# A change to a kernel

A Trainium2 kernel in Tile for eight cores. Each change is traced through the code before it is run; then its result is given, and at the end why.

## The inputs

From the reference program:

~~~python
kernel_name = 'mk_adaln_ffn_d1_seqx_r2_428bd9'
~~~

The reference program's inputs, by name, type and shape, before any split over the cores:

~~~text
x: bfloat16 [32, 128, 2048]
cond_128: bfloat16 [32, 128]
L0_cond_W0: bfloat16 [128, 128]
L0_cond_b0: bfloat16 [128]
L0_cond_W1: bfloat16 [128, 128]
L0_cond_b1: bfloat16 [128]
L0_cond_W2: bfloat16 [128, 8]
L0_cond_b2: bfloat16 [8]
L0_cond_weight: bfloat16 [8, 128, 128, 1]
L0_cond_bias_k: bfloat16 [8, 128]
L0_ffn_W_base: bfloat16 [2048, 2048]
L0_ffn_b_base: bfloat16 [2048]
L0_ffn_W_router: bfloat16 [8, 2048]
L0_ffn_b_router: bfloat16 [8]
L0_ffn_lora_A: bfloat16 [8, 2048, 16]
L0_ffn_lora_B: bfloat16 [8, 16, 2048]
~~~

## The kernel

This version passes the check below.

~~~python
import concourse.bass as bass
import concourse.tile as tile
from concourse import mybir
from concourse.libnrt import PhysicalAddress, logical_to_physical_core_id, get_dma_mask_from_physical
BF = mybir.dt.bfloat16
F32 = mybir.dt.float32
ALU = mybir.AluOpType
ACT = mybir.ActivationFunctionType
AX = mybir.AxisListType
ET = mybir.EngineType
RANKS = [list(range(8))]
S8 = ("core_a", "core_b", "hbm")
def input_shard_spec():
    return {
        "x": (S8, None, None),
        "cond_128": (S8, None),
        "L0_ffn_W_base": (None, S8),
        "L0_ffn_W_router": (None, S8),
        "L0_ffn_lora_A": (None, S8, None),
    }
def kernel(tc, ins, outs):
    nc = tc.nc
    out = outs[0]
    x = ins["x"]
    W = ins["L0_ffn_W_base"]
    NB, P, D = 4, 128, 2048
    NK = 16
    NL = 136
    DEP = mybir.DependencyInfo(mybir.DependencyClass.Sync, mybir.DependencyReason.DATA)
    from contextlib import ExitStack
    es = ExitStack()
    cst = es.enter_context(tc.sbuf_pool(name="cst", bufs=1))
    big = es.enter_context(tc.sbuf_pool(name="big", bufs=1))
    wrk = es.enter_context(tc.sbuf_pool(name="wrk", bufs=2))
    wrk1 = es.enter_context(tc.sbuf_pool(name="wrk1", bufs=1))
    pacc = es.enter_context(tc.psum_pool(name="pacc", bufs=4))
    py = es.enter_context(tc.psum_pool(name="py", bufs=2))
    pl = es.enter_context(tc.psum_pool(name="pl", bufs=1))
    ms = ExitStack()
    ms.enter_context(tc.manual_schedule())
    ident = cst.tile([P, P], BF, name="ident")
    zc = cst.tile([P, 1], F32, name="zc")
    nc.vector.memset(zc[:], 0.0)
    b2r = cst.tile([P, 8], BF, name="b2r")
    nc.vector.memset(b2r[:], 0.0)
    ones4 = cst.tile([P, NB], BF, name="ones4")
    nc.vector.memset(ones4[:], 1.0)
    one0 = cst.tile([P, P], BF, name="one0")
    nc.vector.memset(one0[:], 0.0)
    nc.vector.memset(one0[0:1, :], 1.0)
    condT = cst.tile([P, NB], BF, name="condT")
    w0 = cst.tile([P, P], BF, name="w0")
    b0 = cst.tile([P, 1], BF, name="b0")
    w1 = cst.tile([P, P], BF, name="w1")
    b1 = cst.tile([P, 1], BF, name="b1")
    w2 = cst.tile([P, 8], BF, name="w2")
    bks = cst.tile([P, P], BF, name="bks")
    br = cst.tile([P, 8], BF, name="br")
    wk = cst.tile([P, 8, P], BF, name="wk")
    wr = cst.tile([8, 256], BF, name="wr")
    lb = cst.tile([P, D], BF, name="lb")
    bb = cst.tile([P, D], BF, name="bb")
    wn_all = big.tile([P, 16, 256], BF, name="wn_all")
    wn = [wn_all[:, a0:a0 + n, :] for a0, n in ((0, 2), (2, 2), (4, 4), (8, 4), (12, 4))]
    xb = [big.tile([P, D], BF, name=f"x{b}") for b in range(NB)]
    WID = (256, 256 + NL, 512, 512, 512)
    OFF = (0, 256, 512, 1024, 1536)
    send_all = big.tile([P, 2 * sum(WID)], BF, name="send_all")
    send = [send_all[:, 2 * sum(WID[:i]):2 * sum(WID[:i + 1])].rearrange("p (k c) -> p k c", k=2) for i in range(5)]
    WT = [big.tile([P, NK, 256 if i == 1 else w], BF, name=f"WT{i}") for i, w in enumerate(WID)]
    WTr = big.tile([P, NK, NL], BF, name="WTr")
    send1 = send_all[:, 2 * WID[0]:2 * WID[0] + 2 * WID[1]]
    send[1] = send1[:, 0:512].rearrange("p (k c) -> p k c", k=2)
    sendr = send1[:, 512:].rearrange("p (k c) -> p k c", k=2)
    def load_wn(i):
        n = 128 * (2, 2, 4, 4, 4)[i]
        return nc.sync.dma_start(out=wn[i], in_=W[OFF[i]:OFF[i] + n, :].rearrange("(a p) d -> p a d", p=P))
    nc.gpsimd.dma_start(out=b1[:], in_=ins["L0_cond_b1"][:].rearrange("(p o) -> p o", o=1))
    nc.gpsimd.dma_start(out=w2[:], in_=ins["L0_cond_W2"][:, :])
    nc.gpsimd.dma_start(out=b2r[0:1, :], in_=ins["L0_cond_b2"][:].rearrange("(o k) -> o k", o=1))
    nc.sync.dma_start(out=condT[:], in_=ins["cond_128"][:, :].rearrange("b e -> e b"), allow_slow_non_contiguous=True)
    nc.sync.dma_start(out=w0[:], in_=ins["L0_cond_W0"][:, :])
    nc.sync.dma_start(out=b0[:], in_=ins["L0_cond_b0"][:].rearrange("(p o) -> p o", o=1))
    nc.sync.dma_start(out=w1[:], in_=ins["L0_cond_W1"][:, :])
    load_wn(0)
    nc.sync.dma_start(out=wk[:], in_=ins["L0_cond_weight"][:, :, :, :].rearrange("k o i u -> (k o i u)").rearrange("(p l i) -> p l i", p=P, l=8))
    bbr = cst.tile([P, D], BF, name="bbr")
    nc.vector.memset(bbr[:], 0.0)
    nc.sync.dma_start(out=bbr[0:1, :], in_=ins["L0_ffn_b_base"][:].rearrange("(o k) -> o k", o=1))
    nc.sync.dma_start(out=xb[0][:], in_=x[0, :, :])
    nc.sync.dma_start(
        out=bks[:],
        in_=ins["L0_cond_bias_k"][:, :].unsqueeze(1).to_broadcast([8, 16, P]),
    )
    load_wn(1)
    nc.sync.dma_start(out=wr[:], in_=ins["L0_ffn_W_router"][:, :])
    cc_stack = ExitStack()
    NSLOT = 5
    st = big.tile([P, NSLOT, 7, 512], BF, name="st")
    cc = cc_stack.enter_context(tc.collective(replica_groups=RANKS, shared_outs=[t[:] for t in WT] + [WTr[:], st[:]], sems=30))
    nc.gpsimd.memset(ident[:], 0.0)
    nc.gpsimd.affine_select(out=ident[:], in_=ident[:], compare_op=ALU.not_equal, fill=1.0, base=0, pattern=[[-1, P]], channel_multiplier=1)
    body(tc, nc, ins, out, locals())
    ms.close()
    es.close()
def body(tc, nc, ins, out, env):
    from types import SimpleNamespace
    e = SimpleNamespace(**env)
    NB, P, D, NK, NL = e.NB, e.P, e.D, e.NK, e.NL
    cst, big, wrk, pacc, py, pl = e.cst, e.big, e.wrk, e.pacc, e.py, e.pl
    ident, wn, send, WT, xb, WID, OFF = e.ident, e.wn, e.send, e.WT, e.xb, e.WID, e.OFF
    one0, zc = e.one0, e.zc
    gd = cst.tile([P, 1], F32, name="gd")
    nc.scalar.activation(gd[:], zc[:], ACT.Gelu)
    ones8 = cst.tile([P, 8], F32, name="ones8")
    nc.vector.memset(ones8[:], 1.0)
    invk = cst.tile([P, 8], F32, name="invk")
    for k in range(8):
        nc.vector.memset(invk[:, k:k + 1], 1.0 / (k + 1))
    def transpose_piece(i, evac):
        n = (2, 2, 4, 4, 4)[i]
        last = None
        pt = pacc.tile([P, 2, 512], BF, tag="acc", name="pt")
        for kk in range(2):
            for a in range(n):
                nc.tensor.transpose(pt[:, kk, a * P:(a + 1) * P], wn[i][:, a, kk * P:(kk + 1) * P], ident[:])
        dst = send[i][:, :, 0:n * P]
        if evac == "dve":
            last = nc.vector.tensor_copy(out=dst, in_=pt[:, :, 0:n * P])
        else:
            last = nc.scalar.copy(dst, pt[:, :, 0:n * P])
        return last
    cc_state = {}
    def held(dma, on):
        tc.add_manual_dep(dma.ins, on.ins.name, e.DEP, reason="keep the queue free for the gather")
    b0f = cst.tile([P, 1], F32, name="b0f")
    nc.vector.tensor_copy(out=b0f[:], in_=e.b0[:])
    b1f = cst.tile([P, 1], F32, name="b1f")
    nc.vector.tensor_copy(out=b1f[:], in_=e.b1[:])
    pwm = py.tile([P, P], F32, tag="py", name="pwm")
    def warm(n):
        for _ in range(n):
            nc.tensor.matmul(pwm[:], lhsT=one0[:], rhs=one0[:], start=True, stop=True)
    warm(18)
    p1 = pl.tile([P, NB], F32, tag="lr", name="p1")
    nc.tensor.matmul(p1[:], lhsT=e.w0[:], rhs=e.condT[:], start=True, stop=True)
    h1 = cst.tile([P, NB], BF, name="h1")
    nc.scalar.activation(h1[:], p1[:], ACT.Gelu, bias=b0f[:])
    warm(4)
    p2 = pl.tile([P, NB], F32, tag="rt", name="p2")
    nc.tensor.matmul(p2[:], lhsT=e.w1[:], rhs=h1[:], start=True, stop=True)
    h2 = cst.tile([P, NB], BF, name="h2")
    nc.scalar.activation(h2[:], p2[:], ACT.Gelu, bias=b1f[:])
    w2x = cst.tile([P, 8, 16], BF, name="w2x")
    nc.vector.tensor_copy(out=w2x[:], in_=e.w2[:].unsqueeze(2).to_broadcast([P, 8, 16]))
    b2x = cst.tile([P, 8, 16], BF, name="b2x")
    nc.vector.tensor_copy(out=b2x[:], in_=e.b2r[:].unsqueeze(2).to_broadcast([P, 8, 16]))
    p3 = pl.tile([P, NB, 9], F32, tag="lr", name="p3")
    for b in range(NB):
        nc.tensor.matmul(p3[:, b, 0:8], lhsT=h2[:, b:b + 1].to_broadcast([P, P]), rhs=e.w2[:], start=True, stop=False)
        nc.tensor.matmul(p3[:, b, 0:8], lhsT=one0[:], rhs=e.b2r[:], start=False, stop=True)
    nc.tensor.matmul(p3[:, :, 8], lhsT=w2x[:].rearrange("p k s -> p (k s)"), rhs=h2[:], start=True, stop=False)
    nc.tensor.matmul(p3[:, :, 8], lhsT=b2x[:].rearrange("p k s -> p (k s)"), rhs=e.ones4[:], start=False, stop=True)
    mx = cst.tile([P, NB], F32, name="mx")
    nc.vector.tensor_reduce(out=mx[:], in_=p3[:, :, 0:8], axis=AX.X, op=ALU.max)
    z = cst.tile([P, NB, 9], F32, name="z")
    nc.vector.tensor_tensor(out=z[:], in0=p3[:], in1=mx[:].unsqueeze(2).to_broadcast([P, NB, 9]), op=ALU.subtract)
    m16 = cst.tile([P, 16], F32, name="m16")
    nc.vector.tensor_reduce(out=m16[:], in_=ident[:].rearrange("p (k s) -> p s k", k=8), axis=AX.X, op=ALU.add)
    ev0 = transpose_piece(0, "dve")
    pbs = []
    for q in range(2):
        pbs.append((pacc, py)[q].tile([P, 512], F32, tag=("acc", "py")[q], name="pb"))
        nc.tensor.matmul(pbs[q][:], lhsT=one0[:], rhs=e.bbr[:, q * 512:(q + 1) * 512], start=True, stop=True)
    ex = cst.tile([P, NB, 9], F32, name="ex")
    nc.scalar.activation(ex[:], z[:], ACT.Exp)
    for q in range(2):
        nc.scalar.copy(e.bb[:, q * 512:(q + 1) * 512], pbs[q][:])
    am = cst.tile([P, NB, 16], BF, name="am")
    amop = nc.vector.tensor_tensor(
        out=am[:], in0=ex[:, :, 8:9].to_broadcast([P, NB, 16]),
        in1=m16[:].unsqueeze(1).to_broadcast([P, NB, 16]), op=ALU.mult,
    )
    ssum = cst.tile([P, NB], F32, name="ssum")
    nc.vector.tensor_reduce(out=ssum[:], in_=ex[:, :, 0:8], axis=AX.X, op=ALU.add)
    rs = cst.tile([P, NB], F32, name="rs")
    nc.vector.reciprocal(rs[:], ssum[:])
    pagg = pacc.tile([P, 8, NB, 16], F32, tag="acc", name="pagg")
    for l in range(8):
        nc.tensor.matmul(pagg[:, l, :, :].rearrange("p b s -> p (b s)"), lhsT=e.wk[:, l, :], rhs=am[:].rearrange("p b s -> p (b s)"), start=True, stop=True)
    pb2 = pl.tile([P, 512], F32, tag="rt", name="pb2")
    nc.tensor.matmul(pb2[:], lhsT=one0[:], rhs=e.bbr[:, 1024:1536], start=True, stop=True)
    pab = pacc.tile([P, NB, P], F32, tag="acc", name="pab")
    for b in range(NB):
        nc.tensor.matmul(pab[:, b, :], lhsT=am[:, b, 0:1].to_broadcast([P, P]), rhs=e.bks[:], start=True, stop=True)
    agg = [cst.tile([P, P], BF, name=f"agg{b}") for b in range(NB)]
    agop = []
    aggb = [cst.tile([P, P], BF, name=f"aggb{b}") for b in range(NB)]
    for b in range(NB):
        agop.append(nc.vector.tensor_scalar(
            out=agg[b][:].rearrange("p (s l) -> p s l", l=8), in0=pagg[:, :, b, :].rearrange("p l s -> p s l"),
            scalar1=rs[:, b:b + 1], scalar2=None, op0=ALU.mult,
        ))
        nc.scalar.activation(aggb[b][:], pab[:, b, :], ACT.Copy, scale=rs[:, b:b + 1])
    for h in range(2):
        x1dma = nc.sync.dma_start(out=xb[1][:, h * 1024:(h + 1) * 1024], in_=e.x[1, :, h * 1024:(h + 1) * 1024])
        held(x1dma, agop[0])
    nc.sync.dma_start(out=xb[2][:], in_=e.x[2, :, :])
    for kk in range(2):
        nc.sync.dma_start(
            out=e.sendr[:, kk, 0:128].rearrange("p (e r) -> p e r", e=8),
            in_=ins["L0_ffn_lora_A"][:, kk * P:(kk + 1) * P, :].rearrange("e p r -> p e r"),
        )
    yT = [big.tile([P, NK, P], BF, name=f"yT{b}") for b in range(NB)]
    def y_group(b, g, act=False, pool=None):
        pk = (pool or py).tile([P, 4, P], F32, tag=(("rt" if pool is pl else "acc") if pool else "py"), name="pk")
        for q in range(4):
            k = 4 * g + q
            if act:
                nc.tensor.matmul(pk[:, q, :], lhsT=one0[:], rhs=aggb[b][:], start=True, stop=False)
            nc.tensor.matmul(pk[:, q, :], lhsT=xb[b][:, k * P:(k + 1) * P], rhs=agg[b][:], start=not act, stop=True)
        dst = yT[b][:, 4 * g:4 * g + 4, :]
        if act:
            nc.scalar.copy(dst, pk[:])
        else:
            nc.vector.tensor_tensor(out=dst, in0=pk[:], in1=aggb[b][:].unsqueeze(1).to_broadcast([P, 4, P]), op=ALU.add)
    def ys(b, at):
        return {k: (lambda g=g: y_group(b, g)) for k, g in at.items()}
    def add_residual(b, c0, c1, acc):
        return nc.vector.tensor_tensor(out=xb[b][:, c0:c1], in0=acc, in1=xb[b][:, c0:c1], op=ALU.add)
    def add_bias(b):
        nc.gpsimd.tensor_tensor(out=xb[b][:], in0=xb[b][:], in1=e.bb[:], op=ALU.add)
    def main_first(b, at={}):
        acc = pacc.tile([P, 512], F32, tag="acc", name="acc")
        for k in range(NK):
            if k in at:
                at[k]()
            nc.tensor.matmul(acc[:, 0:256], lhsT=yT[b][:, k, :], rhs=WT[0][:, k, :], start=(k == 0), stop=(k == NK - 1))
        return acc
    cc = e.cc
    posted = {}
    HALF = 8
    def chip_of(arm):
        rank = arm.logical % 8
        phys = [logical_to_physical_core_id(arm.logical - rank + r) for r in range(8)]
        return rank, phys
    def send_to(phys, rank, to, dst, src, sem, local, arm):
        cross = (1 << 16) - 1
        for r in range(8):
            cross &= get_dma_mask_from_physical(phys[rank], phys[r])
        mask = get_dma_mask_from_physical(phys[rank], phys[to])
        if mask != cross:
            mask &= ~cross
        assert bin(mask).count("1") == HALF
        pa = PhysicalAddress.from_phys(phys[to])
        cc.remote_dma(dst, src, remote_sem=sem, pid=pa.pnc, routing_id=pa.rid, dma_engine_mask=mask, local_sem=local)
        if local is cc.sems[13]:
            posted[arm.logical] = posted.get(arm.logical, 0) + HALF
    LOCAL = nc.gpsimd.remote_dma_broadcast_local_sem_inc
    def spread(i, local, k0=0, k1=2):
        inc = cc.remote_dma_broadcast_einops(
            WT[i][:].rearrange("p (r k) c -> p r k c", r=8)[:, :, k0:k1, :].rearrange("p r k c -> p r (k c)"),
            send[i][:, k0:k1, :].rearrange("p k c -> p (k c)"),
            remote_sem=cc.sems[i], repeat="R p f -> S p R f", local_sem=local,
        )
        assert inc == 16
    def gather_router():
        inc = cc.remote_dma_broadcast_einops(
            e.WTr[:].rearrange("p (r k) c -> p r (k c)", r=8), e.sendr.rearrange("p k c -> p (k c)"),
            remote_sem=cc.sems[29], repeat="R p f -> S p R f", local_sem=cc.sems[15],
        )
        cc.wait_inc(cc.sems[29], inc, acquire=[e.WTr[:]])
    def gather_arm(arm, i, via, k0=0, k1=2):
        rank, phys = chip_of(arm)
        local = cc.sems[13]
        halfway = e.st[:, i - 3, 0, 0:256]
        if rank == 0:
            for q, f in enumerate(via):
                if k0 == 0:
                    c = (q % 2) * 256
                    send_to(phys, 0, f, halfway, send[i][:, q // 2, c:c + 256], cc.sems[8 + i], local, arm)
            return
        spread(i, local, k0, k1)
        posted[arm.logical] = posted.get(arm.logical, 0) + LOCAL
        if rank in via and k1 == 2:
            q = via.index(rank)
            c = (q % 2) * 256
            cc.wait_inc(cc.sems[8 + i], HALF, acquire=[halfway])
            for j in range(8):
                send_to(phys, rank, (rank + j) % 8, WT[i][:, q // 2, c:c + 256], halfway, cc.sems[i], local, arm)
    def gathered(i, via=(), parts=1):
        cc.wait_inc(cc.sems[i], (7 * 2 * parts + len(via) * HALF) if via else 16, acquire=[WT[i][:]])
    def gather(i):
        spread(i, cc.sems[14 + i])
        gathered(i)
    whT = cst.tile([P, NB, P], BF, name="whT")
    def sparsemax(b, plr):
        zz = wrk.tile([P, 8], F32, name="zz")
        nc.vector.tensor_tensor(out=zz[:], in0=plr[:, 128:136], in1=e.br[:], op=ALU.add)
        so = wrk.tile([P, 8], F32, name="so")
        nc.vector.max(so[:], zz[:])
        cs = wrk.tile([P, 8], F32, name="cs")
        nc.vector.tensor_tensor_scan(cs[:], ones8[:], so[:], -1.0, ALU.mult, ALU.add)
        nc.vector.tensor_tensor(out=cs[:], in0=cs[:], in1=invk[:], op=ALU.mult)
        tau = wrk.tile([P, 1], F32, name="tau")
        nc.vector.tensor_reduce(out=tau[:], in_=cs[:], axis=AX.X, op=ALU.max)
        nc.vector.tensor_scalar(out=zz[:], in0=zz[:], scalar1=tau[:], scalar2=0.0, op0=ALU.subtract, op1=ALU.max)
        wh = wrk.tile([P, 8, 16], BF, name="wh")
        nc.vector.tensor_tensor(
            out=wh[:], in0=plr[:, 0:128].rearrange("p (e r) -> p e r", e=8),
            in1=zz[:].unsqueeze(2).to_broadcast([P, 8, 16]), op=ALU.mult,
        )
        return wh
    def wht(b, wh):
        pw = py.tile([P, P], BF, tag="py", name="pw")
        nc.tensor.transpose(pw[:], wh[:].rearrange("p e r -> p (e r)"), ident[:])
        nc.scalar.copy(whT[:, b, :], pw[:])
    def finish_first(b, acc):
        nc.tensor.matmul(acc[:, 256:512], lhsT=whT[:, b, :], rhs=e.lb[:, 256:512], start=False, stop=True)
        nc.tensor.matmul(acc[:, 0:256], lhsT=whT[:, b, :], rhs=e.lb[:, 0:256], start=True, stop=True)
        add_residual(b, 0, 512, acc[:])
    def finish_low(b):
        pf = py.tile([P, 256], F32, tag="py", name="pf")
        nc.tensor.matmul(pf[:], lhsT=whT[:, b, :], rhs=e.lb[:, 0:256], start=True, stop=True)
        add_residual(b, 0, 256, pf[:])
    def sent(i):
        cc.wait_inc(
            cc.sems[14 + i], nc.gpsimd.remote_dma_broadcast_local_sem_inc * (2 if i == 1 else 1),
            acquire_for_writing=[send[i]] + ([e.sendr] if i == 1 else []), block_collective=True,
        )
    HK = NK // 2
    tx = big.tile([P, HK, 512], BF, name="tx")
    tA = [
        WT[0][:].rearrange("p k c -> p (k c)").rearrange("p (k c) -> p k c", k=HK),
        tx[:],
        WT[3][:, 0:HK, :],
        e.wn_all[:].rearrange("p a c -> p (a c)").rearrange("p (k c) -> p k c", k=HK),
    ]
    quarters = WT[2][:].rearrange("p k c -> p (k c)").rearrange("p (q k c) -> p q k c", q=4, k=HK)
    tB = [quarters[:, q] for q in range(4)]
    lbd = {"A": e.bbr[:, 0:512], "B": e.bbr[:, 512:768]}
    def sub(dst, a, b):
        nc.vector.tensor_tensor(out=dst, in0=a, in1=b, op=ALU.subtract)
    class Cols:
        def __init__(self, o0, w, n0, n1, t, name):
            self.o0, self.w, self.t = o0, w, t
            self.b11, self.b21 = n0[:, 0:HK, :], n0[:, HK:NK, :]
            self.b12, self.b22 = n1[:, 0:HK, :], n1[:, HK:NK, :]
            self.lbd = lbd[name]
        def combine(self, i):
            t = self.t
            if i == 0:
                sub(t[0], self.b12, self.b11)
            elif i == 1:
                sub(t[1], self.b22, t[0])
            elif i == 2:
                sub(t[2], self.b22, self.b12)
            else:
                sub(t[3], self.b21, t[1])
        def combine_lora(self):
            sub(self.lbd, e.lb[:, self.o0:self.o0 + self.w], e.lb[:, self.o0 + self.w:self.o0 + 2 * self.w])
    class Rows:
        def __init__(self, ba, bc):
            self.ba, self.bc = ba, bc
            self.a11, self.a12 = yT[ba][:, 0:HK, :], yT[ba][:, HK:NK, :]
            self.a21, self.a22 = yT[bc][:, 0:HK, :], yT[bc][:, HK:NK, :]
            s1, s2, s4 = [big.tile([P, HK, P], BF, name=f"s{i}{ba}") for i in (1, 2, 4)]
            self.s = [s1[:], s2[:], self.a21, s4[:]]
        def combine(self, *which):
            s = self.s
            for i in which:
                if i == 0:
                    nc.vector.tensor_tensor(out=s[0], in0=self.a21, in1=self.a22, op=ALU.add)
                else:
                    sub(s[i], *((s[0], self.a11), (self.a11, self.a21), (self.a12, s[1]))[i - 1])
    class Super:
        def __init__(self, rows, cols, name):
            self.r, self.c, self.w = rows, cols, cols.w
            self.tag = name
            self.bank = {}
            self.hooks = {}
            self.ahead = False
        def prod(self, i, lhs, rhs, lora=None):
            w = self.w
            acc = pacc.tile([P, 512], F32, tag="acc", name="acc")
            self.bank[i] = acc[:, 0:w]
            for k in range(HK):
                for f in self.hooks.pop((i, k), ()):
                    f()
                nc.tensor.matmul(acc[:, 0:w], lhsT=lhs[:, k, :], rhs=rhs[:, k, :], start=(k == 0), stop=(lora is None and k == HK - 1))
            if lora is not None:
                nc.tensor.matmul(acc[:, 0:w], lhsT=whT[:, lora[0], :], rhs=lora[1], start=False, stop=True)
        def tmp(self, name):
            if name == "u":
                return wrk.tile([P, self.w], F32, name="u" + self.tag)[:]
            t = (e.wrk1 if name in ("t12", "t22") else wrk).tile([P, 512], F32, name=name)
            return t[:, 0:self.w]
        def cut(self, row, col):
            o0 = self.c.o0 + col * self.w
            return ((self.r.ba, self.r.bc)[row], o0, o0 + self.w)
        def xs(self, row, col):
            b, o0, o1 = self.cut(row, col)
            return xb[b][:, o0:o1]
        def lb(self, col):
            o0 = self.c.o0 + col * self.w
            return e.lb[:, o0:o0 + self.w]
        def add(self, dst, a, b):
            nc.vector.tensor_tensor(out=dst, in0=a, in1=b, op=ALU.add)
        def p1(self):
            self.prod(1, self.r.a11, self.c.b11)
            self.u = self.tmp("u")
            nc.scalar.copy(self.u, self.bank[1])
            self.t11 = self.tmp("t11")
            self.add(self.t11, self.u, self.xs(0, 0))
        def p2(self):
            self.prod(2, self.r.a12, self.c.b21, (self.r.ba, self.lb(0)))
            self.add(self.xs(0, 0), self.bank[2], self.t11)
        def p6(self):
            self.prod(6, self.r.s[1], self.c.t[1])
            self.add(self.u, self.bank[6], self.u)
            self.add(self.xs(0, 1) if self.ahead else self.t12, self.t12, self.u)
        def p5(self):
            self.prod(5, self.r.s[0], self.c.t[0])
            if self.ahead:
                self.add(self.t12, self.bank[5], self.t12)
            else:
                self.t12 = self.tmp("t12")
                self.add(self.t12, self.bank[5], self.xs(0, 1))
            self.t22 = self.tmp("t22")
            self.add(self.t22, self.bank[5], self.xs(1, 1))
        def p7(self):
            self.prod(7, self.r.s[2], self.c.t[2], (self.r.bc, self.lb(1)))
            self.add(self.u, self.bank[7], self.u)
            self.add(self.xs(1, 1), self.t22, self.u)
            self.add(self.u, self.u, self.xs(1, 0))
        def p4(self):
            self.prod(4, self.r.a22, self.c.t[3], (self.r.bc, self.c.lbd))
            self.add(self.xs(1, 0), self.bank[4], self.u)
        def p3_first(self):
            self.ahead = True
            self.prod(3, self.r.s[3], self.c.b22, (self.r.ba, self.lb(1)))
            self.t12 = self.tmp("t12")
            self.add(self.t12, self.bank[3], self.xs(0, 1))
        def p3(self):
            self.prod(3, self.r.s[3], self.c.b22, (self.r.ba, self.lb(1)))
            self.add(self.xs(0, 1), self.bank[3], self.t12)
    accs = {}
    whs = {}
    def main_second(b, tag, at={}, wide=True, after=False):
        acc = pacc.tile([P, 512], F32, tag="acc", name="acc") if wide else None
        plr = pl.tile([P, NL], F32, tag=tag, name="plr")
        def wide_step(k):
            nc.tensor.matmul(acc[:, 256:512], lhsT=yT[b][:, k, :], rhs=WT[1][:, k, :], start=(k == 0), stop=False)
        def router_step(k):
            nc.tensor.matmul(plr[:], lhsT=yT[b][:, k, :], rhs=e.WTr[:, k, :], start=(k == 0), stop=(k == NK - 1))
        for k in range(2 * NK if after else NK):
            if k in at:
                at[k]()
            if wide and k < NK:
                wide_step(k)
            if not after:
                router_step(k)
            elif k >= NK:
                router_step(k - NK)
        accs[b] = acc
        whs[b] = sparsemax(b, plr)
    def main_last(b):
        acc = pacc.tile([P, 512], F32, tag="acc", name="acc")
        for k in range(NK):
            nc.tensor.matmul(acc[:, 0:256], lhsT=yT[b][:, k, :], rhs=WT[1][:, k, 0:256], start=(k == 0), stop=False)
        nc.tensor.matmul(acc[:, 0:256], lhsT=whT[:, b, :], rhs=e.lb[:, 256:512], start=False, stop=True)
        add_residual(b, 256, 512, acc[:, 0:256])
    def first(b, at={}):
        acc = main_first(b, at)
        return add_residual(b, 0, 256, acc[:, 0:256])
    def lora_steps(b, k0, k1):
        return {k0: lambda: wht(b, whs[b]), k1: lambda: finish_first(b, accs[b]) if accs[b] is not None else finish_low(b)}
    def plan_of(cuts):
        plan = []
        unit = at = 0
        for cut in cuts:
            w = cut[2] - cut[1]
            if at + w > 512:
                unit, at = unit + 1, 0
            plan.append((*cut, unit, at, at + w))
            at += w
            if at == 512:
                unit, at = unit + 1, 0
        return plan
    VIA = ((1, 2, 4, 5), (3, 6, 7, 1))
    def exchange(plan, i0, i1, local, between={}):
        st = e.st
        seen = {}
        arrive = []
        for _, _, _, u, s0, _ in plan:
            at = (u % e.NSLOT, sum(1 for v, c in seen if v == u and c < s0))
            seen[(u, s0)] = at
            arrive.append(at)
        order = sorted(set(arrive))
        arrive = [cc.sems[19 + order.index(at)] for at in arrive]
        credit = [cc.sems[5 + v % e.NSLOT] for v in range(plan[-1][3] + 1)]
        units = plan[-1][3] + 1
        closes = {c[3]: i for i, c in enumerate(plan)}
        for arm in tc.SwitchCoreId([ET.Pool, ET.SP], n=128):
            rank = arm.logical % 8
            base = arm.logical - rank
            phys0 = logical_to_physical_core_id(base)
            p0 = PhysicalAddress.from_phys(phys0)
            peers = [logical_to_physical_core_id(base + r) for r in range(1, 8)]
            bits = [bin(get_dma_mask_from_physical(ph, phys0)).count("1") for ph in peers]
            sent = posted.get(arm.logical, 0)
            def give(v):
                for r in range(1, 8):
                    pa = PhysicalAddress.from_phys(peers[r - 1])
                    mask = get_dma_mask_from_physical(phys0, peers[r - 1])
                    cc.remote_sem_update(
                        credit[v], pid=pa.pnc, routing_id=pa.rid, dma_engine_mask=mask & -mask,
                        release=[st[:, v % e.NSLOT, r - 1, :]], local_sem=local,
                    )
                return 7
            for i, (b, o0, o1, u, s0, s1) in enumerate(plan):
                if not i0 <= i < i1:
                    continue
                slot = u % e.NSLOT
                if rank == 0:
                    nc.sync.dma_start(out=out[b, :, o0:o1], in_=xb[b][:, o0:o1])
                    cc.wait_inc(arrive[i], sum(bits), acquire=[st[:, slot, :, s0:s1]])
                    nc.sync.dma_start(
                        out=out[:, :, o0:o1].rearrange("(r b) t o -> b t r o", b=NB)[b, :, 1:8, :],
                        in_=st[:, slot, :, s0:s1],
                    )
                    if i1 == len(plan):
                        for v in (range(u + 1) if i == i0 else [u]):
                            if i >= closes[v] and v + e.NSLOT < units:
                                sent += give(v)
                else:
                    if s0 == 0 and u >= e.NSLOT:
                        cc.wait_inc(credit[u - e.NSLOT], 1, block_collective=True)
                    cc.remote_dma(
                        st[:, slot, rank - 1, s0:s1], xb[b][:, o0:o1], remote_sem=arrive[i],
                        pid=p0.pnc, routing_id=p0.rid,
                        dma_engine_mask=get_dma_mask_from_physical(peers[rank - 1], phys0),
                        local_sem=local,
                    )
                    sent += bits[rank - 1]
                if i in between:
                    piece, kk = between[i]
                    posted[arm.logical] = sent
                    gather_arm(arm, piece, VIA[piece - 3], kk, kk + 1)
                    sent = posted[arm.logical]
            if i1 < len(plan):
                posted[arm.logical] = sent
            if i1 == len(plan):
                cc.wait_inc(local, sent, block_collective=True)
    gather(0)
    nc.gpsimd.dma_start(out=e.br[:], in_=ins["L0_ffn_b_router"][:].rearrange("(o k) -> o k", o=1).to_broadcast([P, 8]))
    y_group(0, 0)
    y_group(0, 1)
    y_group(0, 2, False, pacc)
    y_group(0, 3, False, pacc)
    nc.scalar.copy(e.bb[:, 1024:1536], pb2[:])
    ev1 = transpose_piece(1, "act")
    def router_columns():
        pwr = pl.tile([P, 2, 8], BF, tag="rt", name="pwr")
        for kk in range(2):
            nc.tensor.transpose(pwr[:, kk, :], e.wr[:, kk * P:(kk + 1) * P], ident[0:8, 0:8])
        nc.scalar.copy(e.sendr[:, :, 128:136], pwr[:])
    acc0 = main_first(0, ys(1, {14: 0, 15: 1}))
    router_columns()
    pb = pacc.tile([P, 512], F32, tag="acc", name="pb")
    nc.tensor.matmul(pb[:], lhsT=one0[:], rhs=e.bbr[:, 1536:2048], start=True, stop=True)
    nc.scalar.copy(e.bb[:, 1536:2048], pb[:])
    y_group(1, 2)
    y_group(1, 3, False, pacc)
    r0 = add_residual(0, 0, 256, acc0[:, 0:256])
    held(e.load_wn(2), r0)
    nc.sync.dma_start(out=xb[3][:], in_=e.x[3, :, :])
    e.load_wn(3)
    nc.sync.dma_start(out=e.lb[:], in_=ins["L0_ffn_lora_B"][:, :, :].rearrange("e r o -> (e r) o"))
    gather(1)
    gather_router()
    add_bias(0)
    first(1, {**ys(2, {10: 0, 13: 1})})
    add_bias(1)
    first(2, ys(2, {0: 2, 4: 3}))
    r01, r23 = Rows(0, 1), Rows(2, 3)
    cA = Cols(512, 512, WT[2][:], WT[3][:], tA, "A")
    cB = Cols(1536, 256, WT[4][:, :, 0:256], WT[4][:, :, 256:512], tB, "B")
    A01, A23, B01, B23 = Super(r01, cA, "A"), Super(r23, cA, "A"), Super(r01, cB, "B"), Super(r23, cB, "B")
    tail = ((1, 1), (1, 0), (0, 1))
    plan = plan_of(
        [(1, 0, 512), (3, 0, 512), (0, 0, 256), (2, 0, 256)]
        + [t.cut(0, 0) for t in (A01, A23)]
        + [A01.cut(*rc) for rc in ((0, 1), (1, 1), (1, 0))] + [A23.cut(*rc) for rc in tail]
        + [t.cut(*rc) for t in (B01, B23) for rc in ((0, 0), *tail)]
        + [(0, 256, 512), (2, 256, 512)]
    )
    ev2 = []
    main_second(1, "lr", {12: lambda: ev2.append(transpose_piece(2, "act")), **ys(3, {24: 0, 27: 1, 31: 3}), 30: lambda: y_group(3, 2, False, pl)}, after=True)
    held(e.load_wn(4), ev2[0])
    gather(2)
    transpose_piece(3, "act")
    for arm in tc.SwitchCoreId([ET.Pool], n=128):
        gather_arm(arm, 3, VIA[0], 0, 1)
    add_bias(2)
    first(3)
    main_second(0, "rt", lora_steps(1, 4, 12), wide=False)
    exchange(plan, 0, 1, cc.sems[13], {0: (3, 1)})
    gathered(3, VIA[0], 2)
    add_bias(3)
    r01.combine(0, 1, 3)
    r23.combine(0)
    main_second(3, "lr", lora_steps(0, 11, 14))
    transpose_piece(4, "act")
    main_second(2, "rt", wide=False)
    A01.hooks = {(1, k): [f] for k, f in lora_steps(3, 5, 7).items()}
    A01.p1()
    r01.combine(2)
    r23.combine(1, 3)
    cA.combine_lora()
    cB.combine_lora()
    cA.combine(0)
    A23.hooks = {(1, k): [f] for k, f in lora_steps(2, 3, 5).items()}
    A23.p1()
    exchange(plan, 1, 4, cc.sems[13], {2: (4, 0), 3: (4, 1)})
    gathered(4, VIA[1], 2)
    A01.p2()
    cA.combine(1)
    A23.p2()
    cA.combine(2)
    cA.combine(3)
    A01.p3_first()
    A01.p5()
    A01.p6()
    A01.p7()
    A01.p4()
    r23.combine(2)
    A23.p5()
    A23.p6()
    A23.p7()
    cB.combine(0)
    A23.p4()
    cB.combine(1)
    A23.p3()
    cB.combine(2)
    cB.combine(3)
    for t in (B01, B23):
        t.p1()
        t.p2()
        t.p5()
        t.p6()
        t.p7()
        t.p4()
        t.p3()
    main_last(0)
    main_last(2)
    for i in range(3):
        sent(i)
    exchange(plan, 4, len(plan), cc.sems[13])
    e.cc_stack.close()
~~~

## The check

Each version is built for the chip and then run in the instruction-level simulator with its race detector on. The run must end, and the outputs must be finite and agree with the reference within bounds. A version can fail by a data race, a semaphore race, a deadlock, NaN or inf, wrong values, a read of memory that it has not written, or a refusal by the build. The simulator fills memory that was never written with NaN and refuses most reads of bytes that still belong to an earlier tile. Tile gives a tile its slot at its first write; tiles of one tag take their slots in the order in which the code first writes them, while other ready work may be reordered; a deadlock over slots is found when the kernel is built.

## Change 1, to the kernel above

~~~diff
--- before.py
+++ after.py
@@ -613,20 +613,22 @@
     main_second(3, "lr", lora_steps(0, 11, 14))
     transpose_piece(4, "act")
     main_second(2, "rt", wide=False)
-    A01.hooks = {(1, k): [f] for k, f in lora_steps(3, 5, 7).items()}
+    lora3 = lora_steps(3, 7, 1)
+    A01.hooks = {(1, 7): [lora3[7]]}
     A01.p1()
     r01.combine(2)
     r23.combine(1, 3)
     cA.combine_lora()
     cB.combine_lora()
     cA.combine(0)
-    A23.hooks = {(1, k): [f] for k, f in lora_steps(2, 3, 5).items()}
+    A23.hooks = {(1, 1): [lora3[1]], **{(1, k): [f] for k, f in lora_steps(2, 3, 5).items()}}
     A23.p1()
-    exchange(plan, 1, 4, cc.sems[13], {2: (4, 0), 3: (4, 1)})
-    gathered(4, VIA[1], 2)
+    exchange(plan, 1, 4, cc.sems[13])
     A01.p2()
     cA.combine(1)
     A23.p2()
+    exchange(plan, 4, 6, cc.sems[13], {4: (4, 0), 5: (4, 1)})
+    gathered(4, VIA[1], 2)
     cA.combine(2)
     cA.combine(3)
     A01.p3_first()
@@ -656,5 +658,5 @@
     main_last(2)
     for i in range(3):
         sent(i)
-    exchange(plan, 4, len(plan), cc.sems[13])
+    exchange(plan, 6, len(plan), cc.sems[13])
     e.cc_stack.close()
~~~

### Trace

1. The diff, in order.
 - Hunk 1a: `lora3 = lora_steps(3, 7, 1)`. `wht(3)` moves to k=7 of `A01.p1`, and `finish_first(3)` moves to k=1 of `A23.p1`. This touches the `acc` bank of `accs[3]`, tag "py", `whT[:, 3, :]` and `xb[3][:, 0:512]`.
 - Hunk 1b: `exchange(plan, 1, 4, …)` loses its `between`. A new `exchange(plan, 4, 6, …, {4: (4, 0), 5: (4, 1)})` and `gathered(4, …)` come after `A23.p2()`. This touches `st` slots 1, 3 and 4, sems 4, 12 and 13, and the arrive sems.
 - Hunk 2: the last exchange starts at 6 instead of 4.

2. Hooks. `lora_steps(3, 7, 1)` gives `{7: wht, 1: finish}`, and both keys exist. In `A23.hooks` the keys are (1,1), (1,3) and (1,5), all distinct. `prod` pops (1,1) before the k=1 matmul. `wht(3)` is traced in `A01.p1`, ahead of that, so `whT[:, 3, :]` is written before it is read.

3. Does the longer life of `accs[3]` exhaust "acc" (4 slots)? First writes from it on are acc3, the `pt` of piece 4, `A01.p1`, `A23.p1`: four tiles. `A23.p1` at k=0 replaces a tile from before acc3, which is already read by then (the `acc` or `pt` of earlier calls). acc3 is last read by `add_residual(3, 0, 512, …)` inside `A23.p1`. `A01.p2` then takes a free slot. `main_second(2, …, wide=False)` takes none. The tag does not jam.
 Is `wh` (tag in `wrk`, 2 buffers) overrun? Sparsemax runs in the order 1, 0, 3, 2, and `whs[3]` and `whs[2]` are the two live ones. Nothing writes a fifth.

4. Is item 1 (b=3, cols 0:512) sent before its residual? `exchange(plan, 1, 4)` is traced after `A23.p1`, where `finish_first(3)` wrote `xb[3][:, 0:512]`. Item 3 (b=2, 0:256) comes from `finish_low(2)` at k=5, also earlier. That part holds.

5. Plan by hand. Items 0 and 1 are units 0 and 1. Items 2 and 3 share unit 2 (closed by item 3). Item 4 = (0,512,1024) is unit 3 and item 5 = (2,512,1024) is unit 4. Item 6 = `A01.cut(0,1)` is unit 5, then 7..11 are units 6..10. The eight B cuts of 256 fill units 11..14, and the last two make unit 15, so `units` = 16. `closes` = {0:0, 1:1, 2:3, 3:4, 4:5, 5:6, …}.

6. Exchange 4..6. Items 4 and 5 read columns written by `A01.p2` and `A23.p2`, both traced before. Units 3 and 4 are below `NSLOT` = 5, so no credit wait occurs. Is there a cycle through the relay? Rank 0 waits `arrive[4]`, then posts halves to ranks 3, 6, 7 and 1. The others send item 4, spread k=0, send item 5, spread k=1, and only then do the via ranks wait `cc.sems[12]` for 8. Rank 0 has posted by then, since `arrive[4]` needs only item 4. No cycle. `WT[4]` is first read at `cB.combine(0)`, after `gathered`.

7. Credits in the last exchange. They are granted only under `if i1 == len(plan):`, which is true for the last call alone, so calls 1..4 and 4..6 grant none. In the last call `i0` = 6. Who grants credit[0] before item 6 needs it?
 - Sender, ranks 1..7, i=6: u=5, s0=0, so `if s0 == 0 and u >= e.NSLOT:` is true and `cc.wait_inc(credit[u - e.NSLOT], 1, block_collective=True)` waits on credit[0] = sems[5], before the `remote_dma` that raises `arrive[6]`.
 - Rank 0, i=6: out DMA, then `cc.wait_inc(arrive[i], sum(bits), acquire=[st[:, slot, :, s0:s1]])` with slot 0, then the copy of `st` slot 0 to `out`, and only then `for v in (range(u + 1) if i == i0 else [u])` with v=0..5 and `give(0)`.

8. Could `give(0)` run ahead of that wait? Its `release=[st[:, 0, r - 1, :]]` covers the very bytes that the wait acquires and the copy reads, and it is traced after both. So it stands behind `arrive[6]`.
 In the earlier version `i0` was 4: at i=4 (unit 3, no credit needed) v=0..3 were given, so credit[0] existed before item 6. With 6 as start, the first granting item is itself a slot-reusing item.
 The circle is closed: senders need credit[0], rank 0 needs seven arrivals of item 6, and neither increment can come.

9. Remaining places. The `sent`/`posted` counts carry over: the middle call writes `posted` back because 6 < `len(plan)`. Arrive sems come from the whole plan and do not change with the split.

10. Weighing. Hook moves, banks and the relay of piece 4 hold. The credit loop at item 6 stalls on every schedule, before any wrong output could be compared. The forecast is a hang in the final exchange, with rank 0 waiting on `arrive[6]` and ranks 1 to 7 on credit[0].

Verdict before the run: it deadlocks (chance of passing: 3 in 100).

### Result

The version deadlocked.

~~~text
concourse.bass_interp.DeadlockException: Deadlock detected!
 Core 5 deadlocked waiting for Sem106 (collective_5_88), sem=0 is_ge 1 in instruction I-16682
 Core 5 deadlocked waiting for Sem106 (collective_5_88), sem=0 is_ge 3 in instruction I-17995
 Core 1 deadl
~~~

## Trying a fix

Step 7 names the fault: core 5, a sender, needs Sem106 (collective_5_88), likely `cc.sems[5]`, to reach 1 as credit[0]. The `is_ge 3` likely is unit 15, the third user of that semaphore. The message is cut after `Core 1 deadl`.

~~~diff
--- before.py
+++ after.py
@@ -524,4 +524,8 @@
                 slot = u % e.NSLOT
                 if rank == 0:
+                    if i1 == len(plan) and i == i0:
+                        for v in range(u):
+                            if v + e.NSLOT < units:
+                                sent += give(v)
                     nc.sync.dma_start(out=out[b, :, o0:o1], in_=xb[b][:, o0:o1])
                     cc.wait_inc(arrive[i], sum(bits), acquire=[st[:, slot, :, s0:s1]])
@@ -531,7 +535,6 @@
                     )
                     if i1 == len(plan):
-                        for v in (range(u + 1) if i == i0 else [u]):
-                            if i >= closes[v] and v + e.NSLOT < units:
-                                sent += give(v)
+                        if i >= closes[u] and u + e.NSLOT < units:
+                            sent += give(u)
                 else:
                     if s0 == 0 and u >= e.NSLOT:
~~~

Units 0 to 4 are now credited before rank 0 waits for item 6, each behind its own earlier copy out of `st`. Unit 5 and later are credited after their own copy, so all of 0 to 10 are given once and `sent` still gains 77. The remaining risk is a fault in the moved relay of piece 4 or in the hooks that the deadlock hid; the steps that check them hold. Chance of passing: 87 in 100.

The patched version passed the check.

The run confirms that the credit order was the fault and that nothing else in the change fails the check; the patched version was not run on a chip. The patch cures the fault, adds no wait and gives up nothing of the change. Granting in each earlier call the units it closes might also do. One reading is false: "likely is unit 15". Unit 5's Pool wait holds back that one, so `is_ge 3` is likely the end-of-kernel wait.

## Why change 1 failed

A sender's blocking credit wait must be fed by a grant that does not itself depend on that sender's next item. `give` releases `st` bytes, so it follows every access of them traced earlier. Before the change, the last call began at item 4, unit 3, which needs no credit, and gave credits 0 to 3 there. A chip would hang too: the Trainium skill's page on debugging hangs lists unsatisfiable semaphore waits as a cause.

The trace in hindsight. Steps 7 and 8 decided it, and both hold.

Step 6 is false at "Rank 0 waits `arrive[4]`, then posts halves": that `cc.wait_inc` lacks `block_collective=True`, executes nothing and holds later accesses of the acquired `st` bytes; the halves read `send`, so they need not wait. In step 6, "only then do the via ranks wait" describes a held access of `halfway`, by the sends that read it. The conclusion of no cycle there stands.

The plan recounts to 22 items and 16 units, with item 6 in unit 5. The patched version keeps the hook moves, the banks and the relay of piece 4, which settles those doubts for the simulator.

To carry over. When a credit-controlled exchange is split into more calls, list which call grants each credit and check that every grant is traced before the slot-reusing item that waits for it, since its release would otherwise wait for that item's arrival. Recheck conditions such as `i1 == len(plan)` and `i == i0`, which silently move with the split.
